# A change to a kernel

A Trainium2 kernel in raw Bass. Each change is traced through the code before it is run; then its result is given, and at the end why.

## The inputs

The reference program's inputs, by name, type and shape:

~~~text
x: float32 [2, 1024, 256]
ctx_1024: float32 [2, 64, 256]
mask_Bx1x1xS2_ff0: float32 [2, 1, 1, 64]
L0_attn_fwd_norm: float32 [256]
L0_attn_fwd_inproj: float32 [1024, 256]
L0_attn_fwd_convw: float32 [512, 4]
L0_attn_fwd_convb: float32 [512]
L0_attn_fwd_xproj: float32 [96, 512]
L0_attn_fwd_dtw: float32 [512, 64]
L0_attn_fwd_dtb: float32 [512]
L0_attn_fwd_Alog: float32 [512, 16]
L0_attn_fwd_Dp: float32 [512]
L0_attn_fwd_outproj: float32 [256, 512]
L0_attn_bwd_norm: float32 [256]
L0_attn_bwd_inproj: float32 [1024, 256]
L0_attn_bwd_convw: float32 [512, 4]
L0_attn_bwd_convb: float32 [512]
L0_attn_bwd_xproj: float32 [96, 512]
L0_attn_bwd_dtw: float32 [512, 64]
L0_attn_bwd_dtb: float32 [512]
L0_attn_bwd_Alog: float32 [512, 16]
L0_attn_bwd_Dp: float32 [512]
L0_attn_bwd_outproj: float32 [256, 512]
L0_attn_normf: float32 [256]
L0_xattn_Wq: float32 [256, 256]
L0_xattn_Wk: float32 [256, 256]
L0_xattn_Wv: float32 [256, 256]
L0_xattn_Wo: float32 [256, 256]
L0_ffn_ln1_g: float32 [256]
L0_ffn_ln1_b: float32 [256]
L0_ffn_ln2_g: float32 [256]
L0_ffn_ln2_b: float32 [256]
L0_ffn_w_qkv: float32 [256, 768]
L0_ffn_w_o: float32 [256, 256]
L0_ffn_w_gate: float32 [256, 8]
L0_ffn_w1: float32 [8, 256, 1024]
L0_ffn_b1: float32 [8, 1024]
L0_ffn_w2: float32 [8, 1024, 256]
L0_ffn_b2: float32 [8, 256]
L1_attn_norm_w: float32 [256]
L1_attn_in_proj_w: float32 [1024, 256]
L1_attn_conv_w: float32 [512, 1, 4]
L1_attn_conv_b: float32 [512]
L1_attn_x_proj_w: float32 [48, 512]
L1_attn_dt_proj_w: float32 [512, 16]
L1_attn_dt_proj_b: float32 [512]
L1_attn_A_log: float32 [512, 16]
L1_attn_D: float32 [512]
L1_attn_out_proj_w: float32 [256, 512]
L1_xattn_Wq: float32 [256, 256]
L1_xattn_bq: float32 [256]
L1_xattn_Wk: float32 [256, 256]
L1_xattn_bk: float32 [256]
L1_xattn_Wv: float32 [256, 256]
L1_xattn_bv: float32 [256]
L1_xattn_Wo: float32 [256, 256]
L1_xattn_bo: float32 [256]
L1_ffn_cn_w1: float32 [256, 256]
L1_ffn_cn_b1: float32 [256]
L1_ffn_cn_w2: float32 [256, 128]
L1_ffn_cn_b2: float32 [128]
L1_ffn_cn_w3: float32 [128, 64]
L1_ffn_cn_b3: float32 [64]
L1_ffn_cn_w4: float32 [64, 1]
L1_ffn_cn_b4: float32 [1]
L1_ffn_gc_w1: float32 [256, 128]
L1_ffn_gc_b1: float32 [128]
L1_ffn_gc_w2: float32 [128, 64]
L1_ffn_gc_b2: float32 [64]
L1_ffn_gc_w3: float32 [64, 1]
L1_ffn_gc_b3: float32 [1]
L1_ffn_adaptive_range: float32 [1]
~~~

## The kernel

This version passes the check below. Parts that the changes do not touch are left out, as marked.

~~~python
from contextlib import ExitStack
import concourse.bass as bass
from concourse import mybir
F32 = mybir.dt.float32
BF16 = mybir.dt.bfloat16
ACT = mybir.ActivationFunctionType
ALU = mybir.AluOpType
AX = mybir.AxisListType
P = 128
B, S, D = 2, 1024, 256
T = B * S
KD = D // P
CH = 512
NCH = T // CH
# ... lines 15 to 24 left out
        self.nc, self.ctx, self.dram = nc, ctx, dram
# ... lines 26 to 31 left out
        self.core, self.stack = core, ExitStack()
# ... lines 33 to 40 left out
        core = self.core
# ... lines 42 to 45 left out
        for sem in self.sems:
            core.nc.gpsimd.sem_clear(sem)
        core.cleared += self.sems
    def sb(self, name, shape, dt=F32):
        return self.stack.enter_context(self.core.nc.sbuf_tensor(self.tag + name, shape, dt))
    def psum(self, name, shape, dt=F32):
        return self.stack.enter_context(self.core.nc.psum_tensor(self.tag + name, shape, dt))
    def sem(self, name):
        self.sems.append(self.core.nc.alloc_semaphore(self.tag + name))
        return self.sems[-1]
# ... lines 56 to 60 left out
def tok(c, n=1):
    return bass.ds(c * CH, n * CH)
def start(core, consts):
    nc = core.nc
    with core.scope() as s:
# ... lines 66 to 74 left out
        def _(dve):
            dve.memset(ones[:], 1.0 / D)
# ... lines 77 to 87 left out
def norm(core, consts, src, dst, center, weight=None, bias=None, add_to=None, prefetch=()):
    with core.scope() as s:
        psum = s.psum("stat", [P, 2 * NCH, CH])
        square = s.sb("square", [P, KD, T])
# ... lines 92 to 131 left out
        def _(dve):
            if center:
                for c in range(NCH):
                    dve.wait_ge(mean_ready, c + 1)
                    cs = slice(c * CH, (c + 1) * CH)
                    dve.tensor_tensor(dst[:, :, cs], src[:, :, cs],
                                      psum[:, c, :].unsqueeze(1).to_broadcast([P, KD, CH]),
                                      ALU.subtract).then_inc(centered, 1)
            for c in range(NCH):
                cs = slice(c * CH, (c + 1) * CH)
                dve.wait_ge(rstd_ready, c + 1)
                if weight is None:
                    dve.tensor_tensor(dst[:, :, cs], body[:, :, cs],
                                      rstd[:, c, :].unsqueeze(1).to_broadcast([P, KD, CH]),
# ... lines 146 to 151 left out
                if bias is not None:
                    for k in range(KD):
                        dve.wait_ge(scaled, KD * c + k + 1)
                        dve.tensor_scalar(dst[:, k, cs], dst[:, k, cs], bias[:, k:k + 1], None, ALU.add)\
# ... lines 156 to 160 left out
        def _(act):
# ... lines 162 to 166 left out
            for c in range(NCH):
                act.wait_ge(var_ready, c + 1)
                act.activation(rstd[:, c, :], psum[:, c + NCH, :], ACT.Ln, bias=consts["eps"][:, 0:1])\
# ... lines 170 to 180 left out
def mixers(core, consts, xn, res, x, runs, post, source=None):
    dram = core.dram
    CHUNKS = [(r, b, c) for r in range(len(runs)) for b in range(B) for c in range(BCH)]
# ... lines 184 to 186 left out
    with core.scope() as s:
# ... lines 188 to 190 left out
        w_out = s.sb("w_out", [P, EB, D])
# ... lines 192 to 464 left out
        def _(dve):
# ... lines 466 to 478 left out
            def keep(g, i):
# ... lines 480 to 484 left out
                else:
                    dve.tensor_copy(state[:, i - 1:i + 1].unsqueeze(2), psum[:, at - 1:at + 1, CH - 1:CH]).then_inc(kept, 1)
# ... lines 487 to 501 left out
            def center(c):
                dve.wait_ge(ln_mean, c + 1)
                dve.tensor_tensor(res[:, :, at(c)], x[:, :, at(c)], stat(c, 0).unsqueeze(1).to_broadcast([P, KD, CH]),
                                  ALU.subtract).then_inc(ln_centered, 1)
            def scale_xn(c):
                dve.wait_ge(rms_rstd_ready, c + 1)
                dve.tensor_tensor(xn[:, :, at(c)], res[:, :, at(c)],
                                  rms_rstd[c % 2].unsqueeze(1).to_broadcast([P, KD, CH]), ALU.mult).then_inc(xn_ready, 1)
# ... lines 510 to 547 left out
        def _(act):
# ... lines 549 to 553 left out
            def rms_of(c):
# ... lines 555 to 557 left out
                act.activation(rms_rstd[c % 2], stat(c, 1), ACT.Ln, bias=consts["eps"][:, 1:2], scale=1.0 + EPS)\
# ... lines 559 to 561 left out
            def ln_of(c):
                if c >= 2:
                    act.wait_ge(res_ready, KD * (c - 1))
                act.activation(ln_rstd[c % 2], stat(c, 1), ACT.Ln, bias=consts["eps"][:, 0:1]).then_inc(ln_log, 1)
                act.wait_ge(ln_log, c + 1)
                act.activation(ln_rstd[c % 2], ln_rstd[c % 2], ACT.Exp, scale=-0.5).then_inc(ln_rstd_ready, 1)
            def silu_conv(m):
                w = tile["conv", 0, m]
                act.wait_ge(work_ready[w % 2], w // 2 + 1)
                act.activation(u[:, 0, m, :], bank(w), ACT.Silu, bias=cols[0][:, 0, m:m + 1])\
# ... lines 572 to 578 left out
            def store_conv(g, m):
# ... lines 580 to 583 left out
                act.activation(u[:, g % 2, m, :], bank(w), ACT.Identity, bias=cols[CHUNKS[g][0]][:, 0, m:m + 1])\
# ... lines 585 to 605 left out
            def store_steps(g, m):
                w, bias = tile["dt", g, m], cols[CHUNKS[g][0]][:, 1, m:m + 1]
                act.wait_ge(work_ready[w % 2], w // 2 + 1)
                act.activation(dt[:, g % 2, m, :], bank(w), ACT.Abs, bias=bias)
                act.activation(relu[:, m, :], bank(w), ACT.Relu, bias=bias).then_inc(work_free[w % 2], 1)
# ... lines 611 to 614 left out
            def soft_log(g):
                act.wait_ge(soft_step, g + 1)
                act.activation(dt[:, g % 2, :, :], dt[:, g % 2, :, :], ACT.Ln, bias=consts["one"][:, 0:1])\
# ... lines 618 to 627 left out
            def log_var(g):
                w = tile["var", g, 0]
                act.wait_ge(work_ready[w % 2], w // 2 + 1)
                act.activation(rstd[g % 2], bank(w), ACT.Ln, bias=consts["eps"][:, 0:1]).then_inc(work_free[w % 2], 1)
# ... lines 632 to 813 left out
HD = D // H
SK = 64
QT = S // P
HB = P // HD
PAIRS = H // 2
def cross_attention(core, consts, name, x, causal):
    dram = core.dram
    with core.scope() as s:
        w = s.sb("w", [P, 4, KD, D])
        bias = s.sb("bias", [P, 3, KD])
        v_bias = s.sb("v_bias", [1, D])
        ctx = s.sb("ctx", [P, KD, B, 2, SK])
        pick = s.sb("pick", [P, KD, P])
        h = s.sb("h", [P, KD, T])
        q = s.sb("q", [P, KD, T])
# ... lines 829 to 842 left out
        banks = s.psum("banks", [P, 8, CH])
# ... lines 844 to 881 left out
        def _(sp):
# ... lines 883 to 886 left out
            sp.dma_start(bias[:], dram[name + "_bias"]).then_inc(bias_loaded, 16)
# ... lines 888 to 899 left out
        def _(pe):
# ... lines 901 to 907 left out
            def values_of():
                pe.wait_ge(v_loaded, 2 * 16)
                pe.wait_ge(made, 2)
                for b in range(B):
                    for k in range(KD):
                        pe.matmul(banks[:, SC + 1, b * D:(b + 1) * D], ctx[:, k, b, :, :].rearrange("p c s -> p (c s)"),
                                  w[:, 2, k, :], start=(k == 0), stop=False)
                    mm = pe.matmul(banks[:, SC + 1, b * D:(b + 1) * D], ones_row[:], v_bias[:], start=False, stop=True)
# ... lines 916 to 953 left out
            def rows(c, p):
# ... lines 955 to 975 left out
                if late_here:
                    pe.wait_ge(mask_ready, 1)
                    for r in range(HH):
                        mm = pe.matmul(banks[:, SC + r, 0:KD * P], consts["identb"][:],
                                       late[:, 0:SK].unsqueeze(1).to_broadcast([P, 2 * KD, SK]),
                                       start=False, stop=True)
                if not causal:
# ... lines 983 to 985 left out
                    for r in range(HH):
                        mm = pe.matmul(banks[:, SC + r, :], ones3[r * VW:r * VW + 3, :],
                                       maskb[r * VW:r * VW + 3, b, :].unsqueeze(1).to_broadcast([3, 4 * KD, SK]),
# ... lines 989 to 1081 left out
        def _(dve):
            def center(c):
                dve.wait_ge(mean_ready, c + 1)
                dve.tensor_tensor(h[:, :, at(c)], x[:, :, at(c)],
                                  stat_bank(c, 0).unsqueeze(1).to_broadcast([P, KD, CH]), ALU.subtract)\
                   .then_inc(centered, 1)
            def scale(c):
                dve.wait_ge(rstd_ready, c + 1)
                dve.tensor_tensor(h[:, :, at(c)], h[:, :, at(c)],
                                  rstd[:, c % 2, :].unsqueeze(1).to_broadcast([P, KD, CH]), ALU.mult)\
# ... lines 1092 to 1108 left out
            def add(c, m):
                dve.wait_ge(out_ready, KD * c + m + 1)
                xs = x[:, m, at(c)]
                dve.scalar_tensor_tensor(out=xs, in0=banks[:, GB + m, :], scalar=bias[:, 2, m:m + 1], in1=xs,
                                         op0=ALU.add, op1=ALU.add).then_inc(added, 1)
            dve.memset(ones_row[:], 1.0).then_inc(made, 1)
            dve.tensor_copy(ones_pair[:], consts["pair_mask"][:].unsqueeze(2).to_broadcast([P, 2, HD])).then_inc(made, 1)
# ... lines 1116 to 1137 left out
            for b in range(B):
                for hb in range(KD):
                    dve.tensor_tensor(kd[:, b, hb, :, :],
                                      keys[:, hb, b * SK:(b + 1) * SK].unsqueeze(1).to_broadcast([P, HB, SK]),
                                      consts["head_mask"][:].unsqueeze(2).to_broadcast([P, HB, SK]),
                                      ALU.mult).then_inc(kd_ready, 1)
            dve.wait_ge(v_ready, 1)
            for b in range(B):
                for j in range(2):
                    last = dve.tensor_scalar(
                        vd[:, b, :, j, :],
                        banks[:, SC + 1, b * D:(b + 1) * D].rearrange("p (g j e) -> p g j e", j=2, e=HD)[:, :, j, :],
# ... lines 1150 to 1170 left out
        def _(act):
# ... lines 1172 to 1176 left out
            def log_var(c):
# ... lines 1178 to 1180 left out
                act.activation(rstd[:, c % 2, :], stat_bank(c, 1), ACT.Ln, bias=consts["eps"][:, 0:1]).then_inc(log_ready, 1)
# ... lines 1182 to 1184 left out
            def store_q(c):
                for m in range(KD):
                    act.wait_ge(q_ready, KD * c + m + 1)
                    act.activation(q[:, m, at(c)], banks[:, GB + m, :], ACT.Identity, bias=bias[:, 0, m:m + 1])\
# ... lines 1189 to 1194 left out
            def exp_scores(c, k):
                b = c // BCH
                for half in range(2):
# ... lines 1198 to 1204 left out
                    else:
                        act.activation(to, scores, ACT.Exp, scale=HD ** -0.5, bias=key_cols[:, b:b + 1])\
# ... lines 1207 to 1226 left out
            for m in range(KD):
                act.activation(keys[:, m, :], banks[:, SC, m * P:(m + 1) * P], ACT.Identity, bias=bias[:, 1, m:m + 1])\
# ... lines 1229 to 1248 left out
        def _(pool):
# ... lines 1250 to 1259 left out
            def spread_max(c, i):
# ... lines 1261 to 1264 left out
                pool.tensor_copy(spread[:, i, :, 0:H], nmax[:, i % 2, :].unsqueeze(1).to_broadcast([P, HH, H]))\
# ... lines 1266 to 1290 left out
E = 8
F = 1024
FB = F // P
def self_attention(core, consts, x, h, res, lns):
    dram = core.dram
    with core.scope() as s:
        w_qk = s.sb("w_qk", [P, KD, 2 * D])
        w_v = s.sb("w_v", [P, KD, D])
        w_o = s.sb("w_o", [P, KD, D])
# ... lines 1300 to 1316 left out
        banks = s.psum("banks", [P, 8, CH])
# ... lines 1318 to 1338 left out
        qk_d = core.nc.dram_tensor("qk_parts", (2, PARTS, H, HD, T), BF16, kind="Internal").ap()
# ... lines 1340 to 1417 left out
        def _(pe):
# ... lines 1419 to 1450 left out
            def values(p):
# ... lines 1452 to 1460 left out
                for t in range(2 * p, 2 * p + 2):
                    for k in range(KD):
                        mm = pe.matmul(banks[:, V_BANKS[p], t % 2 * D:(t % 2 + 1) * D], h[:, k, t * P:(t + 1) * P],
# ... lines 1464 to 1592 left out
            with pe.Fori(0, NCH // 2) as c2:
                for j in range(2):
                    for m in range(KD):
                        pe.wait_ge(out_free, c2 * 4 + 2 * j + m + 1)
                        for k in range(KD):
                            mm = pe.matmul(banks[:, 2 * j + m, :], w_o[:, k, m * P:(m + 1) * P],
                                           o[:, k, bass.ds(c2 * 2 * CH + j * CH, CH)],
# ... lines 1600 to 1602 left out
        def _(dve):
            dve.sem_inc(out_free, 4)
            def center(c):
                dve.wait_ge(ln_mean, c + 1)
                dve.tensor_tensor(res[:, :, tok(c)], x[:, :, tok(c)],
                                  banks[:, MEANS[c], :].unsqueeze(1).to_broadcast([P, KD, CH]),
# ... lines 1609 to 1654 left out
            def norm_heads(q, half):
# ... lines 1656 to 1661 left out
                dve.tensor_tensor(on[:, t0:t0 + QT // 2, g * HH:(g + 1) * HH, :], m[:, :, :, 0:HD],
                                  rden[:, half].to_broadcast([P, QT // 2, HH, HD]), ALU.mult).then_inc(misc_read, 1)
# ... lines 1664 to 1707 left out
            with dve.Fori(0, NCH // 2) as c2:
                for j in range(2):
                    for m in range(KD):
                        dve.wait_ge(res_ready, KD * NCH)
                        dve.wait_ge(out_ready, c2 * 4 + 2 * j + m + 1)
                        r = res[:, m, bass.ds(c2 * 2 * CH + j * CH, CH)]
                        dve.tensor_tensor(r, banks[:, 2 * j + m, :], r, ALU.add).then_inc(out_free, 1)
        @block.scalar
        def _(act):
# ... lines 1717 to 1721 left out
            def rstd_of(c):
# ... lines 1723 to 1725 left out
                act.activation(rstd[:, c % 2, 0, :], banks[:, VARS[c], :], ACT.Ln, bias=consts["eps"][:, 1:2],
# ... lines 1727 to 1731 left out
                act.activation(rstd[:, c % 2, 1, :], banks[:, VARS[c], :], ACT.Ln, bias=consts["eps"][:, 0:1])\
# ... lines 1733 to 1802 left out
        def _(pool):
# ... lines 1804 to 1806 left out
                pool.tensor_tensor(parts[:, c % 2, 2, m, :], rest[:, m % 2, :], parts[:, c % 2, 1, m, :], ALU.subtract)\
                    .then_inc(split3, 1)
            def scale_res(c):
                pool.wait_ge(h_ready, KD * (c + 1))
                pool.wait_ge(res_rstd, c + 1)
                for k in range(KD):
                    pool.tensor_tensor(res[:, k, tok(c)], res[:, k, tok(c)], rstd[:, c % 2, 1, :], ALU.mult)\
                        .then_inc(res_ready, 1)
            pool.memset(v[:, :, :, HD + 1:VW], 0.0).then_inc(pads_made, 1)
            pool.memset(v[:, :, :, HD:HD + 1], 1.0).then_inc(pads_made, 1)
            for c in range(NCH):
                for m in range(4):
                    last_part(c, m)
                if c + 1 < NCH:
                    scale_res(c)
            pool.wait_ge(split3, 4 * NCH)
            pool.memset(stack_k[STACK:STACK + PARTS, 0, :, :], 1.0).then_inc(ones_made, 1)
            pool.wait_ge(ones_made, 1)
            scale_res(NCH - 1)
            pool.wait_ge(res_ready, KD * NCH)
# ... lines 1827 to 1838 stand in the diff
        NT = B * QT
# ... lines 1840 to 1847 stand in the diff
        nmax, total, inv, top, top_inv = (col[:, n, :].unsqueeze(2) for n in range(5))
        pair_cmp = s.sb("pair_cmp", [P, NT, E, E])
# ... lines 1850 to 1856 stand in the diff
        high, low = s.sb("high", [P, NP]), s.sb("low", [P, NP])
        low_hot = s.sb("low_hot", [P, NP, P], BF16)
        high_hot = s.sb("high_hot", [P, NP, 3, NR], BF16)
        source, empty, shift = s.sb("source", [P, NR]), s.sb("empty", [P, NR]), s.sb("shift", [P, NR])
        token = s.sb("token", [P, NR], mybir.dt.int32)
        target = s.sb("target", [P, NR], mybir.dt.int32)
# ... lines 1863 to 1877 stand in the diff
        lg = banks[:, 6, 0:NT * E].rearrange("p (t e) -> p t e", e=E)
        ranks = banks[:, 6, NT * E:2 * NT * E]
        totals = banks[:, 6, 2 * NT * E:3 * NT * E]
        flat = banks[0:E, 0:4, :]
        held = banks[:, 7, 0:3 * NR].rearrange("p (v r) -> p v r", v=3)
        ht_d = core.nc.dram_tensor("moe_in_rows", (T, D), F32, kind="Internal").ap()
        ys_d = core.nc.dram_tensor("moe_out_rows", (2 * T + NB * NSL, D), F32, kind="Internal").ap()
        step, exp_done, logits_ready = s.sem("step"), s.sem("exp_done"), s.sem("logits_ready")
        logits_made, logits_kept, ht_stored = s.sem("logits_made"), s.sem("logits_kept"), s.sem("ht_stored")
        high_ready, high_done, low_ready, held_ready = (s.sem("high_ready"), s.sem("high_done"), s.sem("low_ready"),
                                                        s.sem("held_ready"))
        turned_ready, ht_ready = s.sem("turned_ready"), s.sem("ht_ready")
# ... lines 1890 to 1897 stand in the diff
                                                       s.sem("hidden_ready"))
        down_ready, ys_ready = s.sem("down_ready"), s.sem("ys_ready")
        rows_loaded = [s.sem(f"rows_loaded{c}") for c in range(NCH)]
        bias_ready, half_ready, y_ready, y_turned, added = (s.sem("bias_ready"), s.sem("half_ready"), s.sem("y_ready"),
                                                            s.sem("y_turned"), s.sem("added"))
        summed = s.sem("summed")
# ... lines 1904 to 1910 stand in the diff
                      .then_inc(rows_loaded[c], 16)
        @block.sync
# ... lines 1913 to 1930 stand in the diff
            pe.wait_ge(loaded, len(routing) * 16)
            for c in range(NCH):
                for k in range(KD):
                    mm = pe.matmul(flat[:, c, :], w_gate[:, k, :], h[:, k, c * CH:(c + 1) * CH],
                                   start=(k == 0), stop=(k == KD - 1))
                mm.then_inc(logits_made, 1)
            for t in range(NT):
                pe.wait_ge(logits_kept, t // 4 + 1)
                mm = pe.transpose(lg[:, t, :], gate_t[:, t * P:(t + 1) * P], consts["ident"][0:E, 0:E])
            mm.then_inc(logits_ready, 1)
            for t in range(NT):
                if t >= 4 and t % 2 == 0:
                    pe.wait_ge(ht_ready, t // 2 - 1)
                for k in range(KD):
                    mm = pe.transpose(turned[:, t % 4, k * P:(k + 1) * P], h[:, k, t * P:(t + 1) * P],
                                      consts["ident"][:])
                if t % 2:
                    mm.then_inc(turned_ready, 1)
            pe.wait_ge(mask_ready, 1)
            by_expert = mask.rearrange("p t e -> p e t")
            pe.matmul(ranks, ahead[:, 0, :], by_expert, start=True, stop=True)
            pe.matmul(totals, ahead[:, 1, :], by_expert, start=True, stop=True)\
              .then_inc(counted, 1)
            pe.wait_ge(gate_ready, 1)
            for t in range(NT):
                mm = pe.transpose(flat[:, t // 4, t % 4 * P:(t % 4 + 1) * P], gate[:, t, :], consts["ident"][:])
            mm.then_inc(flat_ready, 1)
            for i in range(NP):
                if i % 8 == 0:
                    pe.wait_ge(low_ready, i // 8 + 1)
                if i == 0:
                    pe.wait_ge(high_done, 2)
                mm = pe.matmul(held.rearrange("p v r -> p (v r)"), low_hot[:, i, :],
                               high_hot[:, i, :, :].rearrange("p v r -> p (v r)"), start=(i == 0), stop=(i == NP - 1))
            mm.then_inc(held_ready, 1)
# ... lines 1966 to 2002 stand in the diff
            turn(1)
            first(0)
            for b in range(NB):
                if b + 1 < NB:
                    first(b + 1)
                if b + 2 < NB:
                    turn(b + 2)
                second(b)
            def bias(t2):
                if t2 >= 2:
                    pe.wait_ge(half_ready, 2 * t2 - 2)
                for t in (2 * t2, 2 * t2 + 1):
                    mm = pe.matmul(turned[:, t % 4, :], gate_t[:, t * P:(t + 1) * P], b2[:], start=True, stop=True)
                mm.then_inc(bias_ready, 1)
            pe.wait_ge(xt_ready, NB)
            for t2 in range(2):
                bias(t2)
            for t in range(NT):
                pe.wait_ge(y_ready, t + 1)
# ... lines 2022 to 2027 left out
                if t % 2 and t + 4 < NT:
                    bias(t // 2 + 2)
        @block.vector
        def _(dve):
# ... lines 2032 to 2036 left out
            def wide(v):
                return v.to_broadcast([P, NT, E])
# ... lines 2039 to 2042 left out
            dve.wait_ge(exp_done, 1)
            link(dve.tensor_reduce(total, prob, AX.X, ALU.add))
            link(dve.reciprocal(inv, total))
            link(dve.tensor_tensor(prob, prob, wide(inv), ALU.mult))
            dve.wait_ge(loaded, len(routing) * 16)
            for i in range(E):
                own = prob[:, :, i:i + 1]
                if i:
                    last = dve.tensor_tensor(pair_cmp[:, :, i, 0:i], prob[:, :, 0:i], own.to_broadcast([P, NT, i]), ALU.is_ge)
                if i + 1 < E:
                    last = dve.tensor_tensor(pair_cmp[:, :, i, i + 1:E], prob[:, :, i + 1:E],
                                             own.to_broadcast([P, NT, E - 1 - i]), ALU.is_gt)
            link(last)
            link(dve.tensor_reduce(rank, pair_cmp[:], AX.X, ALU.add))
            dve.tensor_scalar(mask, rank, 1.5, None, ALU.is_lt).then_inc(mask_ready, 1)
            link(dve.scalar_tensor_tensor(out=kept, in0=rank, scalar=1.5, in1=prob, op0=ALU.is_lt, op1=ALU.mult))
            link(dve.tensor_reduce(top, kept, AX.X, ALU.add))
            link(dve.reciprocal(top_inv, top))
            dve.tensor_tensor(gate, kept, wide(top_inv), ALU.mult).then_inc(gate_ready, 1)
            dve.wait_ge(counted, 1)
# ... lines 2063 to 2070 stand in the diff
            link(dve.tensor_tensor_scan(blocks[:, 1, :], again[:, 1:1 + E], blocks[:, 0, :], 0.0, ALU.mult, ALU.add))
            dve.tensor_tensor(block_cmp[:], blocks[:, 1, :].unsqueeze(1).to_broadcast([P, NB, E]),
                              order[:].unsqueeze(2).to_broadcast([P, NB, E]), ALU.is_le)
            link(dve.tensor_tensor(blocks[:, 2, :], blocks[:, 1, :], blocks[:, 0, :], ALU.subtract))
            link(dve.tensor_reduce(owner_f[:].unsqueeze(2), block_cmp[:], AX.X, ALU.add))
            dve.tensor_scalar(owner[:], owner_f[:], E - 1.0, None, ALU.min).then_inc(owner_ready, 1)
            link(dve.tensor_tensor(flat_slot, flat_slot, ranks, ALU.add))
            link(dve.scalar_tensor_tensor(out=slot[:], in0=blocks[:, 2, :].unsqueeze(2).to_broadcast([P, E, NT]),
                                          scalar=float(NSL), in1=slot[:], op0=ALU.mult, op1=ALU.add))
            by_token = slot[:].rearrange("p e t -> p t e")
            for n in range(2):
                link(dve.scalar_tensor_tensor(out=picked, in0=rank, scalar=float(n), in1=by_token,
                                              op0=ALU.is_equal, op1=ALU.mult))
                link(dve.tensor_reduce(place_f[:, n, :].unsqueeze(2), picked, AX.X, ALU.add))
            places = place_f[:].rearrange("p n t -> p (n t)")
            link(dve.tensor_scalar(high[:], places, 1.0 / P, 0.5 / P - 0.5, ALU.mult, ALU.add))
            link(dve.tensor_scalar(high[:], high[:], 12582912.0, None, ALU.add))
            link(dve.tensor_scalar(high[:], high[:], -12582912.0, None, ALU.add))
            link(dve.scalar_tensor_tensor(out=low[:], in0=high[:], scalar=-float(P), in1=places, op0=ALU.mult, op1=ALU.add))
            dve.tensor_tensor(high_hot[:, :, 0, :], iota[:, 0:NR].unsqueeze(1).to_broadcast([P, NP, NR]),
                              high[:].unsqueeze(2).to_broadcast([P, NP, NR]), ALU.is_equal).then_inc(high_ready, 1)
            for i in range(0, NP, 8):
                dve.tensor_tensor(low_hot[:, i:i + 8, :], iota[:].unsqueeze(1).to_broadcast([P, 8, P]),
                                  low[:, i:i + 8].unsqueeze(2).to_broadcast([P, 8, P]), ALU.is_equal).then_inc(low_ready, 1)
            dve.wait_ge(held_ready, 1)
            link(dve.tensor_copy(source[:], held[:, 1, :]))
            link(dve.scalar_tensor_tensor(out=source[:], in0=held[:, 2, :], scalar=float(P), in1=source[:],
                                          op0=ALU.mult, op1=ALU.add))
            link(dve.tensor_scalar(shift[:], source[:], T - 0.5, -float(T), ALU.is_ge, ALU.mult))
            link(dve.tensor_tensor(shift[:], shift[:], source[:], ALU.add))
            dve.tensor_copy(token[:], shift[:]).then_inc(token_ready, 1)
            link(dve.scalar_tensor_tensor(out=empty[:], in0=held[:, 0, :], scalar=0.5, in1=part[:, 1:1 + NR],
                                          op0=ALU.is_lt, op1=ALU.mult))
            link(dve.tensor_tensor(source[:], empty[:], source[:], ALU.add))
            dve.tensor_copy(target[:], source[:]).then_inc(target_ready, 1)
            dve.wait_ge(gate_ready, 1)
            for n in range(2):
                link(dve.scalar_tensor_tensor(out=picked, in0=rank, scalar=float(n), in1=gate,
                                              op0=ALU.is_equal, op1=ALU.mult))
                link(dve.tensor_reduce(share[:, n, :].unsqueeze(2), picked, AX.X, ALU.add))
            def keep_columns(b):
# ... lines 2112 to 2124 stand in the diff
            for b in range(NB):
                if b + 2 < NB:
                    keep_columns(b + 2)
                if 1 <= b <= KD:
                    dve.tensor_tensor(x[:, b - 1, :], x[:, b - 1, :], res[:, b - 1, :], ALU.add).then_inc(summed, 1)
                keep_rows(b)
            dve.wait_ge(summed, KD)
            for t in range(NT):
                if t % 4 == 0:
                    dve.wait_ge(rows_loaded[t // 4], 32)
                dve.wait_ge(bias_ready, t // 2 + 1)
                if t >= 4:
                    dve.wait_ge(y_turned, t - 3)
                dve.scalar_tensor_tensor(out=half_y[:, t % 2, :], in0=rows_in[:, 0, t, :],
                                         scalar=share[:, 0, t:t + 1], in1=turned[:, t % 4, :],
                                         op0=ALU.mult, op1=ALU.add).then_inc(half_ready, 1)
                dve.wait_ge(half_ready, t + 1)
                dve.scalar_tensor_tensor(out=y[:, t % 4, :], in0=rows_in[:, 1, t, :],
                                         scalar=share[:, 1, t:t + 1], in1=half_y[:, t % 2, :],
                                         op0=ALU.mult, op1=ALU.add).then_inc(y_ready, 1)
                if t % 4 == 3:
                    g = t // 4
                    dve.wait_ge(y_turned, t + 1)
                    xv = x[:, :, g * CH:(g + 1) * CH]
                    dve.tensor_tensor(xv, xv, banks[:, 2 * (g % 2):2 * (g % 2) + 2, :], ALU.add).then_inc(added, 1)
        @block.scalar
# ... lines 2151 to 2158 stand in the diff
            act.wait_ge(step, 2)
            act.activation(prob, shifted, ACT.Exp).then_inc(exp_done, 1)
            for t2 in range(NT // 2):
                act.wait_ge(turned_ready, t2 + 1)
                act.activation(ht[:, 2 * t2:2 * t2 + 2, :], turned[:, 2 * (t2 % 2):2 * (t2 % 2) + 2, :], ACT.Copy)\
                   .then_inc(ht_ready, 1)
# ... lines 2165 to 2171 stand in the diff
            for b in range(NB):
                for f in range(FB):
                    if f % 2 == 0:
# ... lines 2175 to 2200 stand in the diff
                               iota[:, 0:NP].unsqueeze(2).to_broadcast([P, NP, NR]), ALU.mult).then_inc(high_done, 1)
            pool.wait_ge(ht_stored, NCH * 16)
            pool.wait_ge(token_ready, 1)
            for b in range(XR):
                gather(b)
            pool.wait_ge(target_ready, 1)
            for b in range(NB):
                if b + XR < NB:
                    gather(b + XR)
                scatter(b)
def coupling(core, consts, r, x, out):
    dram = core.dram
    CYCLES = 3
    with core.scope() as s:
        w1 = s.sb("w1", [P, KD, D])
        w2 = s.sb("w2", [P, KD, P])
        w3 = s.sb("w3", [P, 64])
        w4 = s.sb("w4", [64, 2])
        b12 = s.sb("b12", [P, 3])
        b3 = s.sb("b3", [64, 1])
# ... lines 2221 to 2230 left out
        h1 = s.sb("h1", [P, KD, T])
        h2 = s.sb("h2", [P, T])
        h3 = s.sb("h3", [64, T])
        tf = s.sb("tf", [P, T])
# ... lines 2235 to 2243 left out
        LOADS = ((w1, "c_w1"), (w2, "c_w2"), (w3, "c_w3"), (w4, "c_w4"), (b12, "c_b12"), (b3, "c_b3"),
# ... lines 2245 to 2257 left out
        def _(pe):
            def first(n, m):
# ... lines 2260 to 2263 left out
                for q in range(KD):
                    mm = pe.matmul(psum[:, 2 * (n % 2) + m, :], w1[:, q, m * P:(m + 1) * P], r[:, q, part(n)],
                                   start=(q == 0), stop=(q == KD - 1))
                mm.then_inc(m1, 1)
            def second(n):
# ... lines 2269 to 2271 left out
                for q in range(KD):
                    mm = pe.matmul(psum[:, 4 + n % 2, :], w2[:, q, :], h1[:, q, part(n)], start=(q == 0), stop=(q == KD - 1))
# ... lines 2274 to 2313 left out
        def _(act):
            def store_first(n, m):
                act.wait_ge(m1, n * KD + m + 1)
                act.activation(h1[:, m, part(n)], psum[:, 2 * (n % 2) + m, :], ACT.Gelu, bias=b12[:, m:m + 1]).then_inc(a1, 1)
            def store_second(n):
                act.wait_ge(m2, n + 1)
                act.activation(h2[:, part(n)], psum[:, 4 + n % 2, :], ACT.Gelu, bias=b12[:, 2:3]).then_inc(a2, 1)
            def store_third(n):
                act.wait_ge(m3, n + 1)
                act.activation(h3[:, part(n)], psum[0:64, 6, :], ACT.Gelu, bias=b3[:, 0:1]).then_inc(a3, 1)
            def store_fourth(n):
# ... lines 2325 to 2327 left out
                act.activation(tf[:, part(n)], psum[:, 7, :], ACT.Tanh, bias=one_each[:, 0:1], scale=0.5).then_inc(a4, 1)
# ... lines 2329 to 2334 left out
            act.activation(gh1[:], psum[:, 7, 0:B], ACT.Gelu, bias=gb[:, 0:1], scale=1.0 / S).then_inc(g_done, 1)
            store_second(0)
            act.wait_ge(g_ready, 2)
            act.activation(gh2[:], psum[0:64, 7, 0:B], ACT.Gelu, bias=gb[0:64, 1:2]).then_inc(g_done, 1)
            store_first(1, 0)
            act.wait_ge(g_ready, 3)
            act.activation(gf[:], psum[:, 7, 0:B], ACT.Tanh, bias=one_each[:, 1:2], scale=0.5).then_inc(g_done, 1)
# ... lines 2342 to 2354 left out
        def _(dve):
# ... lines 2356 to 2362 left out
            dve.tensor_copy(w4b[:], w4[:].unsqueeze(2).to_broadcast([64, 2, P])).then_inc(made, 1)
# ... lines 2364 to 2370 left out
            for y in range(CYCLES):
                for c in range(NCH):
# ... lines 2373 to 2379 left out
                    dve.tensor_tensor(twist[:, c % 2, :, :], rc, t.unsqueeze(1).to_broadcast([P, KD, CH]),
# ... lines 2381 to 2388 left out
def cols(a, n):
    return a.reshape(n, P).T
def rows(a):
    return a.reshape(-1, P, a.shape[-1]).transpose(1, 0, 2)
def mamba_arrays(name, inproj, xproj, dtw, outproj, convw, convb, dtb, skip, alog, rank):
    import numpy as np
    x = np.zeros((XD, EI), np.float32)
    x[0:rank] = xproj[0:rank]
    taps = np.zeros((P, EB * TAPS, P), np.float32)
    taps[np.arange(P), :, np.arange(P)] = convw.reshape(EB, P, TAPS).transpose(1, 0, 2).reshape(P, EB * TAPS)
    x[BC0:XD] = xproj[rank:].reshape(2, NS, EI).transpose(1, 0, 2).reshape(2 * NS, EI)
    return {
        f"{name}_in": rows(inproj.T), f"{name}_x": rows(x.T), f"{name}_dt": dtw.T,
        f"{name}_out": rows(outproj.T),
# ... lines 2403 to 2406 left out
def xattn_arrays(name, i, p, transposed, biased):
    import numpy as np
    w = [i[p + k].T if transposed else i[p + k] for k in ("Wq", "Wk", "Wv", "Wo")]
    none = np.zeros(D, np.float32)
# ... lines 2411 to 2413 left out
def layout(i):
    a = {"xT": rows(i["x"].reshape(T, D).T)}
# ... lines 2416 to 2420 left out
    a |= mamba_arrays("m1", i[p + "in_proj_w"], i[p + "x_proj_w"], i[p + "dt_proj_w"], i[p + "out_proj_w"],
                      i[p + "conv_w"], i[p + "conv_b"], i[p + "dt_proj_b"], i[p + "D"], i[p + "A_log"], 16)
    import numpy as np
    a |= xattn_arrays("x0", i, "L0_xattn_", True, False)
    a |= xattn_arrays("x1", i, "L1_xattn_", False, True)
    a["ctxT"] = rows(i["ctx_1024"].reshape(B * SK, D).T).reshape(P, KD, B, SK)
    a["key_mask"] = i["mask_Bx1x1xS2_ff0"].reshape(1, B, SK)
    f = "L0_ffn_"
    qkv = i[f + "w_qkv"].reshape(D, 3, H, HD)
    a["a0_qk"] = rows(qkv[:, 0:2].reshape(D, 2 * D))
    a["a0_v"] = rows(qkv[:, 2].reshape(D, D))
    a["a0_o"] = rows(i[f + "w_o"])
    tri = np.where(np.arange(P)[None] > np.arange(P)[:, None], np.float32(-1e30), np.float32(0))
    a["tri"] = np.stack([tri, tri.T], 1)
    a["lns"] = np.stack([cols(i[f + n], KD) for n in ("ln1_g", "ln1_b", "ln2_g", "ln2_b")], 1)
    a["moe_gate"] = rows(i[f + "w_gate"])
    a["moe_w1"] = np.stack([np.concatenate([rows(i[f + "w1"][e]).reshape(P, KD * F), i[f + "b1"][e].reshape(FB, P).T], 1)
                            for e in range(E)])
    a["moe_w2"] = np.stack([rows(i[f + "w2"][e]).reshape(P, FB * D) for e in range(E)])
    a["moe_b2"] = i[f + "b2"]
# ... lines 2441 to 2447 stand in the diff
                                   1).astype(np.float32)
    a["moe_ahead"] = np.stack([np.triu(np.ones((P, P), np.float32), 1), np.ones((P, P), np.float32)], 1)
    g = "L1_ffn_"
    a["c_w1"], a["c_w2"], a["c_w3"] = rows(i[g + "cn_w1"]), rows(i[g + "cn_w2"]), i[g + "cn_w3"]
    a["c_w4"] = np.concatenate([i[g + "gc_w3"], i[g + "cn_w4"]], 1)
    a["c_b12"] = np.concatenate([cols(i[g + "cn_b1"], KD), cols(i[g + "cn_b2"], 1)], 1)
    a["c_b3"] = i[g + "cn_b3"][:, None]
    a["g_w1"], a["g_w2"] = rows(i[g + "gc_w1"]), i[g + "gc_w2"]
    gb = np.zeros((P, 2), np.float32)
    gb[:, 0], gb[0:64, 1] = i[g + "gc_b1"], i[g + "gc_b2"]
    a["g_b"] = gb
    each = np.empty((P, 4), np.float32)
    each[:, 0], each[:, 1], each[:, 2] = i[g + "cn_b4"], i[g + "gc_b3"], i[g + "adaptive_range"]
    each[:, 3] = np.where(np.arange(P) < P // 2, 1, -1)
    a["c_each"] = each
    part = np.arange(P)
    a["head_mask"] = (part[:, None] // HD == np.arange(HB)).astype(np.float32)
    a["pair_mask"] = (part[:, None] // SK == np.arange(2)).astype(np.float32)
    key = np.arange(SK)
    never = np.float32(-1e30)
    a["late"] = np.concatenate([np.where(key[None] > part[:, None], never, np.float32(0)),
                                np.where(part[:, None] % SK > part[None], never, np.float32(0))], 1)
    a["key_cols"] = np.tile(i["mask_Bx1x1xS2_ff0"].reshape(B, SK).T, (2, 1))
    head = 4 * (part // 32)[:, None, None] + KD * np.arange(KD)[None, :, None] + (part // SK)[None, None, :]
    a["pick"] = (part[:, None, None] % 32 == head).astype(np.float32)
# ... lines 2473 to 2475 left out
def program(nc, dram, out, stages=range(6)):
    with ExitStack() as ctx:
        core = Core(nc, ctx, dram)
        def sb(name, shape, dt=F32):
            return ctx.enter_context(nc.sbuf_tensor(name, shape, dt))
        x = sb("x", [P, KD, T])
# ... lines 2482 to 2487 left out
        if 0 in stages:
            with core.scope() as s:
                res = s.sb("res", [P, KD, T])
                xn = s.sb("xn", [P, KD, T])
# ... lines 2492 to 2495 left out
        if 2 in stages:
            with core.scope() as s:
                lns = s.sb("lns", [P, 4, KD])
                res = s.sb("res", [P, KD, T])
                h = s.sb("h", [P, KD, T])
                self_attention(core, consts, x, h, res, lns)
                loaded = s.sem("loaded")
                routing = {key: s.sb(key, dram["moe_" + key].shape)
                           for key in ("gate", "b2", "before", "again", "sizes", "order", "ahead", "iota", "part")}
                norm(core, consts, res, h, True, weight=lns[:, 2, :], bias=lns[:, 3, :],
                     prefetch=[(t[:], dram["moe_" + key], loaded) for key, t in routing.items()])
                experts(core, consts, h, res, x, routing, loaded)
        if 3 in stages:
            with core.scope() as s:
                res = s.sb("res", [P, KD, T])
                xn = s.sb("xn", [P, KD, T])
# ... lines 2512 to 2514 left out
        if 5 in stages:
            with core.scope() as s:
                h = s.sb("h", [P, KD, T])
                norm(core, consts, x, h, True)
                coupling(core, consts, h, x, out)
def kernel(**inputs):
# ... lines 2521 to 2525 left out
    dram = {k: nc.dram_tensor(f"in_{k}", v.shape, mybir.dt.from_np(v.dtype), kind="ExternalInput").ap()
            for k, v in arrays.items()}
    out = nc.dram_tensor("out", (P, KD, T), F32, kind="ExternalOutput").ap()
# ... lines 2529 to 2531 left out
    return np.ascontiguousarray(y.transpose(1, 0, 2).reshape(D, T).T).reshape(B, S, D)
~~~

## The check

Each version is built for the chip and then run in the instruction-level simulator with its race detector on. The run must end, and the outputs must be finite and agree with the reference within bounds. A version can fail by a data race, a semaphore race, a deadlock, NaN or inf, wrong values, a read of memory that it has not written, or a refusal by the build. The simulator fills memory that was never written with NaN and refuses most reads of bytes that still belong to an earlier tile.

## Change 1, to the kernel above

~~~diff
--- before.py
+++ after.py
@@ -1827,12 +1827,15 @@
             for slot in range(1, SLOTS):
                 pool.memset(stack_k[STACK:STACK + PARTS, slot, :, :], 1.0).then_inc(ones_made, 1)
                 pool.wait_ge(ones_made, slot + 1)
-NSL = 256
+NSL = 128
+HS = NSL // P
+SIZES = T // NSL
+WR = 3
 NB = (2 * T + E * (NSL - 1)) // NSL
 W1ROW = KD * F + FB
 W2ROW = FB * D
 NR = NB * NSL // P
-XR = 3
+XR = 4
 def experts(core, consts, h, res, x, routing, loaded):
     dram = core.dram
     with core.scope() as s:
@@ -1840,8 +1843,8 @@
         NP = 2 * NT
         w_gate, b2, before, again, sizes, order, ahead, iota, part = (
             routing[key] for key in ("gate", "b2", "before", "again", "sizes", "order", "ahead", "iota", "part"))
-        w1 = s.sb("w1", [P, 2, W1ROW])
-        w2 = s.sb("w2", [P, 2, W2ROW])
+        w1 = s.sb("w1", [P, WR, W1ROW])
+        w2 = s.sb("w2", [P, WR, W2ROW])
         small = s.sb("small", [P, 8, NT, E])
         shifted, prob, rank, kept, gate, picked, mask, count = (small[:, n] for n in range(8))
         col = s.sb("col", [P, 5, NT])
@@ -1850,7 +1853,7 @@
         slot = s.sb("slot", [P, E, NT])
         blocks = s.sb("blocks", [P, 3, E])
         block_cmp = s.sb("block_cmp", [P, NB, E])
-        size_cmp = s.sb("size_cmp", [P, E, E])
+        size_cmp = s.sb("size_cmp", [P, E, SIZES])
         owner_f = s.sb("owner_f", [P, NB])
         owner = s.sb("owner", [P, NB], mybir.dt.int32)
         place_f = s.sb("place_f", [P, 2, NT])
@@ -1863,15 +1866,15 @@
         share = s.sb("share", [P, 2, NT])
         ht = s.sb("ht", [P, NT, D])
         gate_t = s.sb("gate_t", [E, T])
-        xs = s.sb("xs", [P, XR, 2, D])
+        xs = s.sb("xs", [P, XR, HS, D])
         xt = s.sb("xt", [P, 2, KD, NSL])
         hidden = s.sb("hidden", [P, 2, FB, NSL])
-        ys = s.sb("ys", [P, 2, 2, D])
+        ys = s.sb("ys", [P, 2, HS, D])
         rows_in = s.sb("rows_in", [P, 2, NT, D])
         half_y = s.sb("half_y", [P, 2, D])
         y = s.sb("y", [P, 4, D])
         banks = s.psum("banks", [P, 8, CH])
-        up = banks[:, 0:4, :].rearrange("p b (f t) -> p (b f) t", f=2)
+        up = banks[:, 0:4, :].rearrange("p b (f t) -> p b f t", f=2 * P // NSL * 2)[:, :, 0:2, :]
         turned = banks[:, 4:6, :].rearrange("p b (f t) -> p (b f) t", f=2)
         xs_t = banks[:, 4:6, :]
         down = banks[:, 6:8, :]
@@ -1890,8 +1893,8 @@
         mask_ready, counted, gate_ready, flat_ready, gate_stored = (
             s.sem("mask_ready"), s.sem("counted"), s.sem("gate_ready"), s.sem("flat_ready"), s.sem("gate_stored"))
         owner_ready, token_ready, target_ready = s.sem("owner_ready"), s.sem("token_ready"), s.sem("target_ready")
-        w1_loaded = [s.sem("w1_loaded0"), s.sem("w1_loaded1")]
-        w2_loaded = [s.sem("w2_loaded0"), s.sem("w2_loaded1")]
+        w1_loaded = [s.sem(f"w1_loaded{n}") for n in range(WR)]
+        w2_loaded = [s.sem(f"w2_loaded{n}") for n in range(WR)]
         xs_loaded = [s.gather_sem(f"xs_loaded{n}") for n in range(XR)]
         ys_stored = [s.gather_sem("ys_stored0"), s.gather_sem("ys_stored1")]
         xs_turned, xt_ready, up_ready, hidden_ready = (s.sem("xs_turned"), s.sem("xt_ready"), s.sem("up_ready"),
@@ -1904,7 +1907,7 @@
         block = s.block()
         def load_results(engine, n):
             for parity in range(2):
-                engine.wait_ge(ys_stored[parity], (NB + 1 - parity) // 2 * 32)
+                engine.wait_ge(ys_stored[parity], (NB + 1 - parity) // 2 * 16 * HS)
             for c in range(NCH):
                 engine.dma_start(rows_in[:, n, 4 * c:4 * c + 4, :],
                                  ys_d[n * T + c * CH:n * T + (c + 1) * CH, :].rearrange("(t p) d -> p t d", p=P))\
@@ -1913,18 +1916,18 @@
         def _(sp):
             def load_first(b):
                 e = sp.value_load(owner[0:1, b:b + 1], min_val=0, max_val=E - 1)
-                sp.dma_start(w1[:, b % 2, :], dram["moe_w1"][bass.ds(e, 1), :, :].rearrange("e p w -> (e p) w"))\
-                  .then_inc(w1_loaded[b % 2], 16)
+                sp.dma_start(w1[:, b % WR, :], dram["moe_w1"][bass.ds(e, 1), :, :].rearrange("e p w -> (e p) w"))\
+                  .then_inc(w1_loaded[b % WR], 16)
             for c in range(NCH):
                 sp.wait_ge(ht_ready, 2 * c + 2)
                 sp.dma_start(ht_d[c * CH:(c + 1) * CH, :].rearrange("(t p) d -> p t d", p=P), ht[:, 4 * c:4 * c + 4, :])\
                   .then_inc(ht_stored, 16)
             sp.wait_ge(owner_ready, 1)
-            for b in range(2):
+            for b in range(WR):
                 load_first(b)
-            for b in range(NB - 2):
+            for b in range(NB - WR):
                 sp.wait_ge(hidden_ready, (b + 1) * FB)
-                load_first(b + 2)
+                load_first(b + WR)
             load_results(sp, 0)
         @block.tensor
         def _(pe):
@@ -1966,37 +1969,37 @@
             pe.wait_ge(gate_stored, 1)
             pe.wait_ge(ht_ready, NT // 2)
             def turn(b):
-                pe.wait_ge(xs_loaded[b % XR], (b // XR + 1) * 32)
+                pe.wait_ge(xs_loaded[b % XR], (b // XR + 1) * 16 * HS)
                 if b >= 2:
                     pe.wait_ge(xt_ready, b - 1)
                 for k in range(KD):
-                    for half in range(2):
+                    for half in range(HS):
                         mm = pe.transpose(xs_t[:, b % 2, k * NSL + half * P:k * NSL + (half + 1) * P],
                                           xs[:, b % XR, half, k * P:(k + 1) * P], consts["ident"][:])
                 mm.then_inc(xs_turned, 1)
             def first(b):
                 pe.wait_ge(xt_ready, b + 1)
-                pe.wait_ge(w1_loaded[b % 2], (b // 2 + 1) * 16)
+                pe.wait_ge(w1_loaded[b % WR], (b // WR + 1) * 16)
                 for f in range(FB):
                     if b and f % 2 == 0:
                         pe.wait_ge(hidden_ready, (b - 1) * FB + f + 2)
                     for k in range(KD):
-                        mm = pe.matmul(up[:, f, :], w1[:, b % 2, k * F + f * P:k * F + (f + 1) * P], xt[:, b % 2, k, :],
+                        mm = pe.matmul(up[:, f // 2, f % 2, :], w1[:, b % WR, k * F + f * P:k * F + (f + 1) * P], xt[:, b % 2, k, :],
                                        start=(k == 0), stop=(k == KD - 1))
                     if f % 2:
                         mm.then_inc(up_ready, 1)
             def second(b):
-                pe.wait_ge(w2_loaded[b % 2], (b // 2 + 1) * 16)
+                pe.wait_ge(w2_loaded[b % WR], (b // WR + 1) * 16)
                 pe.wait_ge(hidden_ready, (b + 1) * FB)
                 if b >= 2:
                     pe.wait_ge(ys_ready, b - 1)
                 elif b:
                     pe.wait_ge(target_ready, 1)
-                for half in range(2):
+                for half in range(HS):
                     for f in range(FB):
                         mm = pe.matmul(down[:, b % 2, half * D:(half + 1) * D],
                                        hidden[:, b % 2, f, half * P:(half + 1) * P],
-                                       w2[:, b % 2, f * D:(f + 1) * D],
+                                       w2[:, b % WR, f * D:(f + 1) * D],
                                        start=(f == 0), stop=(f == FB - 1))
                 mm.then_inc(down_ready, 1)
             turn(0)
@@ -2063,8 +2066,8 @@
             running = count.rearrange("p t e -> p (t e)")
             link(dve.tensor_tensor_scan(running, again[:], totals, 0.0, ALU.mult, ALU.add))
             by_tile = running.rearrange("p (e t) -> p e t", e=E)
-            dve.tensor_tensor(size_cmp[:], by_tile[:, :, NT - 1:NT].to_broadcast([P, E, E]),
-                              sizes[:].unsqueeze(1).to_broadcast([P, E, E]), ALU.is_gt)
+            dve.tensor_tensor(size_cmp[:], by_tile[:, :, NT - 1:NT].to_broadcast([P, E, SIZES]),
+                              sizes[:].unsqueeze(1).to_broadcast([P, E, SIZES]), ALU.is_gt)
             flat_slot = slot[:].rearrange("p e t -> p (e t)")
             link(dve.tensor_tensor(flat_slot, running, totals, ALU.subtract))
             link(dve.tensor_reduce(blocks[:, 0, :].unsqueeze(2), size_cmp[:], AX.X, ALU.add))
@@ -2112,13 +2115,13 @@
                 dve.wait_ge(xs_turned, b + 1)
                 if b >= 2:
                     dve.wait_ge(up_ready, (b - 1) * (FB // 2))
-                dve.tensor_copy(xt[:, b % 2, :, :], xs_t[:, b % 2, :].rearrange("p (k t) -> p k t", k=KD))\
+                dve.tensor_copy(xt[:, b % 2, :, :], xs_t[:, b % 2, 0:KD * NSL].rearrange("p (k t) -> p k t", k=KD))\
                    .then_inc(xt_ready, 1)
             def keep_rows(b):
                 dve.wait_ge(down_ready, b + 1)
                 if b >= 2:
-                    dve.wait_ge(ys_stored[b % 2], b // 2 * 32)
-                dve.tensor_copy(ys[:, b % 2, :, :], down[:, b % 2, :].rearrange("p (s d) -> p s d", s=2))\
+                    dve.wait_ge(ys_stored[b % 2], b // 2 * 16 * HS)
+                dve.tensor_copy(ys[:, b % 2, :, :], down[:, b % 2, 0:HS * D].rearrange("p (s d) -> p s d", s=HS))\
                    .then_inc(ys_ready, 1)
             for b in range(2):
                 keep_columns(b)
@@ -2151,8 +2154,8 @@
         def _(act):
             def load_second(b):
                 e = act.value_load(owner[0:1, b:b + 1], min_val=0, max_val=E - 1)
-                act.dma_start(w2[:, b % 2, :], dram["moe_w2"][bass.ds(e, 1), :, :].rearrange("e p w -> (e p) w"))\
-                  .then_inc(w2_loaded[b % 2], 16)
+                act.dma_start(w2[:, b % WR, :], dram["moe_w2"][bass.ds(e, 1), :, :].rearrange("e p w -> (e p) w"))\
+                  .then_inc(w2_loaded[b % WR], 16)
             for c in range(NCH):
                 act.wait_ge(logits_made, c + 1)
                 act.activation(gate_t[:, c * CH:(c + 1) * CH], flat[:, c, :], ACT.Copy).then_inc(logits_kept, 1)
@@ -2165,7 +2168,7 @@
             act.wait_ge(flat_ready, 1)
             act.activation(gate_t[:], flat.rearrange("e c t -> e (c t)"), ACT.Copy).then_inc(gate_stored, 1)
             act.wait_ge(owner_ready, 1)
-            for b in range(2):
+            for b in range(WR):
                 load_second(b)
             act.wait_ge(high_ready, 1)
             act.activation(high_hot[:, :, 1, :], high_hot[:, :, 0, :], ACT.Copy, scale=part[:, 0:1]).then_inc(high_done, 1)
@@ -2175,26 +2178,26 @@
                         act.wait_ge(up_ready, b * (FB // 2) + f // 2 + 1)
                     if f == 0 and b >= 2:
                         act.wait_ge(down_ready, b - 1)
-                    act.activation(hidden[:, b % 2, f, :], up[:, f, :], ACT.Gelu_apprx_tanh,
-                                   bias=w1[:, b % 2, KD * F + f:KD * F + f + 1]).then_inc(hidden_ready, 1)
-                if 1 <= b < NB - 1:
+                    act.activation(hidden[:, b % 2, f, :], up[:, f // 2, f % 2, :], ACT.Gelu_apprx_tanh,
+                                   bias=w1[:, b % WR, KD * F + f:KD * F + f + 1]).then_inc(hidden_ready, 1)
+                if 1 <= b < NB + 1 - WR:
                     act.wait_ge(down_ready, b)
-                    load_second(b + 1)
+                    load_second(b - 1 + WR)
             load_results(act, 1)
         @block.gpsimd
         def _(pool):
             def gather(b):
                 if b >= XR:
                     pool.wait_ge(xs_turned, b - XR + 1)
-                for half in range(2):
+                for half in range(HS):
                     pool.indirect_dma_start(out=xs[:, b % XR, half, :], out_offset=None, in_=ht_d,
-                                            in_offset=bass.IndirectOffsetOnAxis(ap=token[:, 2 * b + half:2 * b + half + 1], axis=0))\
+                                            in_offset=bass.IndirectOffsetOnAxis(ap=token[:, HS * b + half:HS * b + half + 1], axis=0))\
                         .then_inc(xs_loaded[b % XR], 16)
             def scatter(b):
                 pool.wait_ge(ys_ready, b + 1)
-                for half in range(2):
+                for half in range(HS):
                     pool.indirect_dma_start(out=ys_d,
-                                            out_offset=bass.IndirectOffsetOnAxis(ap=target[:, 2 * b + half:2 * b + half + 1], axis=0),
+                                            out_offset=bass.IndirectOffsetOnAxis(ap=target[:, HS * b + half:HS * b + half + 1], axis=0),
                                             in_=ys[:, b % 2, half, :], in_offset=None).then_inc(ys_stored[b % 2], 16)
             pool.wait_ge(high_ready, 1)
             pool.tensor_tensor(high_hot[:, :, 2, :], high_hot[:, :, 0, :],
@@ -2441,7 +2444,7 @@
     a["moe_before"] = np.broadcast_to(np.tril(np.ones((E, E), np.float32), -1), (P, E, E))
     first = (np.arange(E * B * QT) % (B * QT) == 0)
     a["moe_again"] = np.broadcast_to(np.where(first, np.float32(0), np.float32(1)), (P, E * B * QT))
-    a["moe_sizes"] = np.broadcast_to(np.arange(E, dtype=np.float32) * NSL, (P, E))
+    a["moe_sizes"] = np.broadcast_to(np.arange(SIZES, dtype=np.float32) * NSL, (P, SIZES))
     a["moe_order"] = np.broadcast_to(np.arange(NB, dtype=np.float32), (P, NB))
     a["moe_iota"] = np.broadcast_to(np.arange(P, dtype=np.float32), (P, P))
     a["moe_part"] = np.concatenate([np.arange(P)[:, None], 2 * T + np.arange(NB * NSL).reshape(NR, P).T],
~~~

### Trace

1. The hunks in order.
 - Constants: NSL 256→128, new HS=1, SIZES=16, WR=3, XR 3→4; NB and NR follow.
 - `w1`, `w2`: WR slots. `size_cmp` becomes [P,8,16].
 - `xs`, `ys` take HS, `xt` and `hidden` shrink through NSL, and `up` gets a new view of banks 0-3.
 - Semaphores `w1_loaded`, `w2_loaded`: three each; `xs_loaded`: four.
 - `load_results`: threshold `16 * HS`.
 - SP: `load_first` ring of WR.
 - PE: `turn`, `first`, `second` indices and counts.
 - DVE: `size_cmp` shapes, `keep_columns`, `keep_rows`.
 - ACT: `load_second` ring, `up` indices, prefetch bound.
 - Pool: gather and scatter column `HS * b + half`.
 - Host: `moe_sizes` of 16 entries.

2. Constants. NB = (4096 + 8*127)//128 = 5112//128 = 39; NR = 39. The blocks needed are at most sum ceil(c_e/128) ≤ 5112/128, so 39 suffices. SIZES = 16: thresholds are 0,128,...,1920. An expert receives at most 2048 tokens, because a token's two choices are distinct, so counting `is_gt` gives ceil(c/128) up to 16. Would eight thresholds have been left somewhere? `sizes` takes its shape from `dram["moe_" + key].shape`, and the host array is (P,16); both operands of `size_cmp` broadcast to [P,8,16]. Closed.

3. Slot tables. Places run below 4992, so `high` is 0..38 and fits `iota[:, 0:NR]`; `low` is 0..127. `held` takes 3*39 = 117 columns of bank 7. The row p of column r is slot 128r+p. Block b must hold slots 128b..128b+127, which is column `HS * b + half` = b. `part[:, 1:1+NR]` is built by the host from the same NB and NR, giving targets 4096..9087, while `ys_d` has 4096+4992 = 9088 rows. The block start is multiplied by `float(NSL)` = 128, consistent. Empty slots gather token 0 and scatter to spare rows, so no unwritten memory is read.

4. Space, in bytes per partition. `w1` 3*2056*4 = 24672 and `w2` 3*2048*4 = 24576. Their growth is 16416; `hidden` gives back 8192, and `xs`, `xt`, `ys` 2048 each. Total: x, res, h 49152; lns 32; w1+w2 49248; small 4096; col 320; slot 512; blocks 96; block_cmp 1248; size_cmp 512; owner_f and owner 312; place_f 128; pair_cmp 4096; high and low 256; low_hot 8192; high_hot 32*3*39*2 = 7488; source, empty, shift, token, target 780; share 128; ht 16384; gate_t 8192; xs 4096; xt 2048; hidden 8192; ys 2048; rows_in 32768; half_y 2048; y 4096. These sum to 206468. Routing: 64+1024+256+512+64+156+1024+512+160 = 3772, giving 210240. The Trainium skill's SBUF page gives about 208 KiB usable, so by that figure about 2,600 remain for `consts`. The names visible there are a ones matrix (512 if [P,P]), `ident` 512, `identb` 256 and narrow columns, roughly 1.3 KiB. The allocations in lines 66 to 74 and 2482 to 2487 are left out. The net growth is 16416-14336+256+512+128+64+32-1344-140-28 = 1560. It fits by what is printed, with about 1.2 KiB left; this is a real residual risk.

5. PSUM views. `f=2 * P // NSL * 2` is 4, so each bank is four 128-column pieces and `[:, :, 0:2, :]` keeps two. Matmul f=0 writes bank 0 columns 0..127, f=1 columns 128..255, f=7 bank 3. Does the `start` of f=1 damage f=0? By the Trainium skill's PSUM page, start clears bits but not data, and the f=0 group has already ended. Can ACT read a bank under PE writes? `up_ready` is incremented only after the odd f, and the next block waits for `(b - 1) * FB + f + 2`: for b=1, f=0 it is 2, both pieces of bank 0 read. For b=38, f=6 it is 37*8+8 = 304, block 37 fully read. Different banks hold different pairs, so there is no collision.

6. w1 ring. The prelude loads blocks 0,1,2; the loop b=0..35 waits for hidden_ready (b+1)*8 and loads b+3, ending at 38. For b=0 it waits for 8 and loads block 3 into slot 0. Has everything finished with slot 0? ACT's bias read is the instruction that increments `hidden_ready`, and each needed an `up_ready`, so PE's reads are over. PE waits for `(b // WR + 1) * 16`: block 3 waits for 32, block 38 (slot 2) for 13*16 = 208, and blocks 2,5,...,38 are 13 loads. One load per semaphore is in flight, since block b was awaited by `first(b)` before b+3 is issued.

7. w2 ring. ACT preloads 0,1,2. In iterations 1..36 (`b < NB + 1 - WR` = 37) it waits for `down_ready` b and loads b+2. At b=1, second(0) is complete and block 3 enters slot 0. At b=36, second(35) is complete and block 38 enters slot 2, last used by 35. All 39 are loaded. Does ACT's wait close a cycle? At b=1 it needs second(0), preceded on PE by first(1) and turn(2). first(1) needs hidden_ready at most 8, turn(2) needs xs block 2 and `xt_ready` 1; second(0) needs w2 slot 0 and hidden_ready 8. None needs ACT's block 3 load. At b=36, second(35) needs block 35, loaded at iteration 33. No cycle.

8. Gather ring. Pool gathers 0..3, then gather(b+4) waits for `xs_turned` b+1, thus turn(b) has read slot b%4. turn(4) waits for 32 on `xs_loaded[0]`, and turn(38) for 10*16 = 160 on `xs_loaded[2]`: blocks 2,6,...,38 are ten. With HS=1, one DMA of 16 per block. Could the deeper wait starve scatter? Pool's gather at b waits only for turn(b). PE's turn(b) precedes second(b-2)'s successors and needs xt_ready b-1, while keep_columns(b) precedes keep_rows(b) in DVE's loop. The scatter needed by keep_rows(b), number b-2, is issued after gather(b+2), which needs turn(b-2) only. Closed.

9. xt, ys and down. `turn` writes 256 columns of bank 4+b%2 as k*128; the copy reads `0:KD * NSL` = 0:256 and splits it by k=2. keep_columns(2) waits for `up_ready` 4, first(0) complete, before overwriting xt slot 0. second(b) writes 256 columns of bank 6+b%2 and waits for `ys_ready` b-1; `keep_rows` reads 0:256 with s=1. keep_rows(2) waits for `ys_stored[0]` 16, exactly scatter(0); keep_rows(38) waits for 19*16 = 304, the scatters 0,2,...,36. Bank 7 still held `held`: second(1) waits for `target_ready`, after its last reader.

10. Results. `load_results` waits for (40)//2*16 = 320 for the 20 even blocks and 39//2*16 = 304 for the 19 odd ones. All result rows have landed before reading. The tail waits for `xt_ready` NB = 39, matching 39 keep_columns. `hidden` slot reuse at b=2 waits for `down_ready` 1, second(0). The engines of all changed operands stay the same: PE and DVE/ACT on PSUM, Pool and DMA on SBUF and DRAM only.

11. Semaphores. Three are added: one `w1_loaded`, one `w2_loaded`, one gather semaphore. The helper `gather_sem` and scope release are in left-out lines. The core has 256, of which some are reserved; the printed experts list holds around fifty, so a refusal is unlikely.

12. Weighing. No printed line gives a fault. The riskiest access is the refill of w2 slot (b-1)%3, closed by `act.wait_ge(down_ready, b)`; the w1 refill is closed by `hidden_ready`. What remains is the SBUF total, within about 1.2 KiB of the limit with unseen constants, and it would show as a build refusal. The forecast is a pass.

Verdict before the run: it passes the check (chance of passing: 86 in 100).

### Result

The version passed the check.

## Why change 1 passed

A near version failed with a data race:

~~~text
PsumBankConflict: PSUM bank conflict (core 0): Activation READ(s8_banks) and the earlier PE WRITE(s8_banks) both use PSUM bank 0, partitions 0-31, and nothing orders them: the earlier instruction is PE instruction #3292 and engine Activation is only synchronized with PE instructions through #3288.
Prior Instruction I-16284 :  PE Matmult out=[dt.float32@s8_banks_set+384:[[4096, 128], [1, 128]]] in=[dt.float32@s8_xt_set+128:[[512, 128], [1, 128]], dt.float32@s8_w1_set+1408:[[6168, 128], [1, 128]]] start_tensor_calc=False stop_tensor_calc=True tile_size=(128, 128) tile_position=(0, 0)  update:S[s8_up_ready]++1
[cut]
~~~

From that version to this one:

~~~diff
--- before.py
+++ after.py
@@ -1875,5 +1875,5 @@
         y = s.sb("y", [P, 4, D])
         banks = s.psum("banks", [P, 8, CH])
-        up = banks[:, 0:4, :].rearrange("p (r b) (f t) -> p r (b f) t", r=2, f=4)
+        up = banks[:, 0:4, :].rearrange("p b (f t) -> p b f t", f=2 * P // NSL * 2)[:, :, 0:2, :]
         turned = banks[:, 4:6, :].rearrange("p b (f t) -> p (b f) t", f=2)
         xs_t = banks[:, 4:6, :]
@@ -1982,8 +1982,8 @@
                 pe.wait_ge(w1_loaded[b % WR], (b // WR + 1) * 16)
                 for f in range(FB):
-                    if b >= 2 and f % 2 == 0:
-                        pe.wait_ge(hidden_ready, (b - 2) * FB + f + 2)
+                    if b and f % 2 == 0:
+                        pe.wait_ge(hidden_ready, (b - 1) * FB + f + 2)
                     for k in range(KD):
-                        mm = pe.matmul(up[:, b % 2, f, :], w1[:, b % WR, k * F + f * P:k * F + (f + 1) * P], xt[:, b % 2, k, :],
+                        mm = pe.matmul(up[:, f // 2, f % 2, :], w1[:, b % WR, k * F + f * P:k * F + (f + 1) * P], xt[:, b % 2, k, :],
                                        start=(k == 0), stop=(k == KD - 1))
                     if f % 2:
@@ -2179,5 +2179,5 @@
                     if f == 0 and b >= 2:
                         act.wait_ge(down_ready, b - 1)
-                    act.activation(hidden[:, b % 2, f, :], up[:, b % 2, f, :], ACT.Gelu_apprx_tanh,
+                    act.activation(hidden[:, b % 2, f, :], up[:, f // 2, f % 2, :], ACT.Gelu_apprx_tanh,
                                    bias=w1[:, b % WR, KD * F + f:KD * F + f + 1]).then_inc(hidden_ready, 1)
                 if 1 <= b < NB + 1 - WR:
~~~

The weak point is the smaller `up` piece. At `NSL` = 128 a bank could hold four f pieces, yet PE signals after every two, at `if f % 2:`. The rule, from the PSUM skill page and enforced by the message, is that two engines must be ordered per bank and quadrant, even at disjoint columns.

The slice `[:, :, 0:2, :]` keeps two pieces per bank, so f=0,1 are the only pieces in bank 0 and the increment after f=1 ends PE's work there. Before the next block writes that bank, `pe.wait_ge(hidden_ready, (b - 1) * FB + f + 2)` waits until ACT has read both pieces.

The near version packed four pieces per bank with `(r b) (f t) -> p r (b f) t`, alternating bank pairs by block. ACT could begin reading bank 0 after f=1, and nothing ordered that read against PE's writes of f=2 and f=3 there. The message fits: PE #3292 writes offset 384 with weights at 1408 = 1024 + 384, which is f=3, k=1; ACT is ordered only through #3288, four matmuls earlier, so f=1, k=1. The ACT instruction is not printed; it is likely the read of f=0 or f=1. Its wait, `(b - 2) * FB + f + 2`, looks back to block b-2 and does nothing within a block.

The trace in hindsight. The forecast was right. Step 5 decided it: it placed f=0,1 in bank 0 and f=7 in bank 3, used the increment after odd f, and recounted the reuse waits as 2 and 304; both agree with the code. The space total recounts to 206468 + 3772 = 210240. Step 4 estimated `consts` and relied on left-out allocations; the pass settles that the build accepts the space. Step 11 relied on left-out `gather_sem` and scope release, which the pass also settles for the build and the checker. Step 12 named the w2 refill as the riskiest access, whereas the near run failed in the `up` banks that step 5 had closed. The pass settles nothing about the chip, not run.

To carry over. When matmul output pieces shrink so that more fit in a PSUM bank, check that the producer's increment still covers every piece it will write in that bank before the other engine reads, and that the reuse wait covers every read of the bank.
